# A change to a kernel

A Trainium2 kernel in raw Bass. Each change is traced through the code before it is run; then its result is given, and at the end why.

## The inputs

The reference program's inputs, by name, type and shape:

~~~text
L0_attn_x: float32 [2, 2048, 256]
L0_attn_norm_w: float32 [256]
L0_attn_in_proj_w: float32 [1024, 256]
L0_attn_conv_w: float32 [512, 4]
L0_attn_conv_b: float32 [512]
L0_attn_x_proj_w: float32 [48, 512]
L0_attn_dt_proj_w: float32 [512, 16]
L0_attn_dt_proj_b: float32 [512]
L0_attn_A_log: float32 [512, 16]
L0_attn_D: float32 [512]
L0_attn_out_proj_w: float32 [256, 512]
L0_ffn_w1_w: float32 [1024, 256]
L0_ffn_w1_s: float32 [1024]
L0_ffn_w2_w: float32 [1024, 256]
L0_ffn_w2_s: float32 [1024]
L0_ffn_h1_w: float32 [1024, 1024]
L0_ffn_h1_s: float32 [1024]
L0_ffn_h2_w: float32 [1024, 1024]
L0_ffn_h2_s: float32 [1024]
L0_ffn_w3_w: float32 [256, 1024]
L0_ffn_w3_s: float32 [256]
~~~

## The kernel

This version passes the check below. Parts that the changes do not touch are left out, as marked.

~~~python
from contextlib import ExitStack
import concourse.bass as bass
from concourse import mybir
ALU = mybir.AluOpType
ACT = mybir.ActivationFunctionType
AX = mybir.AxisListType
F32 = mybir.dt.float32
F32R = mybir.dt.float32r
I32 = mybir.dt.int32
P = 128
T = 256
TT = T // P
LN_EPS = 1e-5
RMS_EPS = 1.1920928955078125e-07
LN_EXP = "natural_log_exp_and_others"
class Steps:
    def __init__(self, sem, names):
        self.sem, self.names = sem, list(names)
        self.per_chunk = len(self.names)
    def at(self, chunk, name):
        return chunk * self.per_chunk + (2 * self.per_chunk + self.names.index(name) + 1)
    def piece(self, chunk, index):
        return chunk * (16 * self.per_chunk) + index * 16 + (2 * self.per_chunk + 1) * 16
def build(nc, x, in_proj, x_proj, dt_proj, out_proj, w1, w2, h1, h2, w3, cols, w3_s, out):
    B, L, DM = x.shape
    R, DI = dt_proj.shape
    N = (x_proj.shape[1] - R) // 2
    HID = w1.shape[1]
    CONV = 4
    DT, KM, HM = DI // P, DM // P, HID // P
    CHUNKS = B * L // T
    PER_SEQ = L // T
    assert B == 2 and PER_SEQ % 2 == 0 and N % 2 == 0 and (DT, KM, HM, TT) == (4, 2, 8, 2) and DM == T
    at, col_at = 0, {}
# ... lines 35 to 42 left out
    with ctx:
# ... lines 44 to 66 left out
        u_ext = sb("u_ext", [P, DT, CONV - 1 + T])
# ... lines 68 to 70 left out
        X = [sb(f"X{i}", [P, DT, T]) for i in range(2)]
        xdbl = sb("xdbl", [XC, T])
        CT = [sb(f"CT{i}", [P, TT, N]) for i in range(2)]
        e_sp = sb("e_sp", [P, DT, T])
        hn = e_sp[:, 0:2, :]
        hT = e_sp[:, 2:4, :]
# ... lines 77 to 82 left out
        LOADS, PER_LOAD = 8, N // 8
        Bs = sb("Bs", [P, 2, PER_LOAD, T])
        b_rows = nc.dram_tensor("b_rows", [2, N * T], F32, kind="Internal")
        acc = sb("acc", [P, TT, DI])
        S = [sb(f"S{i}", [P, DT, T]) for i in range(3)]
# ... lines 88 to 91 left out
        carry = sb("carry", [P, N, DT])
        first_decay = sb("first_decay", [P, N, DT])
        carried = sb("carried", [P, N, DT])
        zeros = sb("zeros", [P, DT])
# ... lines 96 to 99 left out
        xf_hi = sb("xf_hi", [P, KM, T], F32R)
        Rw = sb("Rw", [P, HM, T])
        Ghi = sb("Ghi", [P, HM, T], F32R)
        Glo = sb("Glo", [P, HM, T], F32R)
        xf_lo = sb("xf_lo", [P, KM, T], F32R)
# ... lines 105 to 117 left out
        dA = [pb(f"dA{i}", [P, 2, T]) for i in range(2)]
        sT = [pb(f"sT{i}", [P, DI]) for i in range(TT)]
        hP = [pb(f"hP{i}", [P, 2, T]) for i in range(2)]
        fP = [pb(f"fP{i}", [P, 2, T]) for i in range(2)]
        def c_(name, i, n=1):
# ... lines 123 to 129 stand in the diff
        acc_vec = Steps(sem("acc_vec"), [f"y{t}_{n}" for n in range(N) for t in range(TT)])
        tail_vec = Steps(sem("tail_vec"),
                         ["y_d0", "y_d1", "yz0", "yz1", "o_add", "o_stats", "o_aggr", "x_stats", "x_aggr", "xf_lo"] + [f"b{m}" for i in B_ORDER for m in (2 * i, 2 * i + 1)])
# ... lines 133 to 139 stand in the diff
        tail_act = Steps(sem("tail_act"),
                         ["o_base", "o_norm", "xf", "xf_hi"] + [f"a{m}" for m in range(HM)]
                         + ["silu1", "silu0", "hi0_1", "hi0_0"] + [f"h1_{m}" for m in range(HM - 1)]
                         + ["gelu1_0", f"h1_{HM - 1}", "hi1_0", "gelu1_1", "hi1_1"])
        end_act = Steps(sem("end_act"), [f"h2_{m}" for m in range(HM - 1)]
                        + ["gelu2_0", f"h2_{HM - 1}", "hi2_0", "gelu2_1", "hi2_1", "w3", "norm"])
        head_pe = Steps(sem("head_pe"), ["hT", "z0", "z1", "u0", "u1", "xp", "cT", "d0", "d1"])
        turn_pe = Steps(sem("turn_pe"), [f"t{t}_{n}" for n in range(N) for t in range(TT)])
        tail_pe = Steps(sem("tail_pe"),
                        ["yT0", "yT1", "out", "xfT"] + [f"a{i}" for i in range(HM // 2)] + [f"b{i}" for i in B_ORDER]
                        + [f"h1_{m}" for m in range(HM)])
        end_pe = Steps(sem("end_pe"), [f"h2_{m}" for m in range(HM)] + ["w3"])
        head_pool = Steps(sem("head_pool"), ["first_rate", "X"])
# ... lines 153 to 180 left out
        carry_clear = sem("carry_clear")
# ... lines 182 to 189 left out
        def iterate(engine, body):
# ... lines 191 to 193 left out
            with engine.Fori(0, CHUNKS // 2 - 2) as j:
                body(j * 2 + 2, 0, scan=True, head=True, tail=True, end=True,
                     seq_start=(j * 2 == PER_SEQ - 2), j=j)
                body(j * 2 + 3, 1, scan=True, head=True, tail=True, end=True,
                     head_seq_start=(j * 2 == PER_SEQ - 4))
# ... lines 199 to 219 left out
        def ring(par, use):
            return fP[(par + USES.index(use)) % 2]
        def last_reader(c, use, tail=True, end=True):
# ... lines 223 to 246 left out
        def _(sp):
# ... lines 248 to 276 left out
            def body(c, par, scan=False, head=False, tail=False, end=False, prepare=False,
# ... lines 278 to 317 left out
                if head and not (isinstance(c, int) and c + 2 >= CHUNKS):
                    sp.wait_ge(head_act.sem, head_act.at(c + 1, "hn"))
# ... lines 320 to 329 left out
        def _(pool):
            start(pool, head_ln, tail_ln, end_ln, head_pool, carry_pool, scan_pool, tail_pool, end_pool)
            pool.memset(carry[:, :, :], 0.0).then_inc(carry_clear, 1)
            pool.memset(zeros[:, :], 0.0).then_inc(carry_clear, 1)
            for i, v in enumerate(CONSTS):
                pool.memset(consts[:, i, :], v).then_inc(carry_clear, 1)
            pool.wait_ge(carry_clear, 2 + len(CONSTS))
# ... lines 337 to 363 left out
            def front(c, par, n):
# ... lines 365 to 367 left out
                if n == 0:
                    pool.wait_ge(head_pool.sem, head_pool.at(c, "X"))
# ... lines 370 to 378 left out
            def carry_in(c, half, first):
                rows = slice(half * N // 2, (half + 1) * N // 2)
                def clear():
                    pool.wait_ge(head_act.sem, head_act.at(c, "first_decay"))
                    pool.wait_ge(carry_act.sem, carry_act.at(c - 1, f"h{(half + 1) * N // 2 - 1}"))
                    pool.wait_ge(scan_pool.sem, scan_pool.at(c - 1, f"dBu{(half + 1) * N // 2 - 1}"))
                    none = zeros[:, None, :].broadcast_to([P, N // 2, DT])
                    pool.tensor_tensor(carried[:, rows, :], none, none, ALU.add).then_inc(carry_pool.sem, 1)
                def decayed():
                    pool.wait_ge(head_act.sem, head_act.at(c, "first_decay"))
                    pool.wait_ge(carry_act.sem, carry_act.at(c - 1, f"h{(half + 1) * N // 2 - 1}"))
                    pool.wait_ge(scan_pool.sem, scan_pool.at(c - 1, f"dBu{(half + 1) * N // 2 - 1}"))
                    pool.tensor_tensor(carried[:, rows, :], carry[:, rows, :], first_decay[:, rows, :],
                                       ALU.mult).then_inc(carry_pool.sem, 1)
                if isinstance(first, bool):
                    if first:
                        clear()
                    else:
                        decayed()
                else:
                    with pool.If(first):
                        clear()
                    with pool.Else():
                        decayed()
                pool.wait_ge(carry_pool.sem, carry_pool.at(c, ("low", "high")[half]))
            def head_step(h, hp, hs, first):
                if hs == 3:
                    pool.wait_ge(head_vec.sem, head_vec.at(h, "x_aggr"))
                    normal(head_ln, h, "", hmv, hsm, 0)
                if hs == 4:
                    r1, m, q, r2 = hsm[:, 0, :], hsm[:, 5, :], hsm[:, 6, :], hsm[:, 9, :]
                    pool.tensor_tensor(q, r1, r1, ALU.mult).then_inc(head_ln.sem, 1)
                    pool.wait_ge(head_ln.sem, head_ln.at(h, "q1"))
                    pool.tensor_tensor(q, q, hmv[:, :, 1], ALU.mult).then_inc(head_ln.sem, 1)
                    pool.wait_ge(head_ln.sem, head_ln.at(h, "q2"))
                    pool.tensor_tensor(q, q, rms_eps, ALU.add).then_inc(head_ln.sem, 1)
                    root(head_ln, h, ["w2", "h2", "g2", "s2", "sw2", "n2", "r2"], q, hsm[:, 7, :], hsm[:, 8, :], r2)
                    pool.tensor_tensor(hsm[:, 10, :], r1, r2, ALU.mult).then_inc(head_ln.sem, 1)
                    pool.wait_ge(head_ln.sem, head_ln.at(h, "r12"))
                    pool.tensor_tensor(hsm[:, 11, :], m, hsm[:, 10, :], ALU.mult).then_inc(head_ln.sem, 1)
                    pool.wait_ge(head_ln.sem, head_ln.at(h, "nmr"))
                    pool.wait_ge(tail_act.sem, tail_act.at(h - 2, "o_base"))
                    pool.tensor_tensor(mr[hp][:, :, :], hsm[:, 0:2, :],
                                       zeros[:, 0:2 * TT].rearrange("p (a t) -> p a t", t=TT),
                                       ALU.add).then_inc(head_ln.sem, 1)
                if hs == 28:
                    pool.wait_ge(head_vec.sem, head_vec.at(h, "delta"))
                    pool.wait_ge(carry_pool.sem, carry_pool.at(h - 1, "high"))
                    pool.wait_ge(A_made, 2)
                    pool.tensor_tensor(first_decay[:, :, :], A[:, :].rearrange("p (d n) -> p n d", n=N),
                                       delta[hp][:, None, :, 0].broadcast_to([P, N, DT]),
# ... lines 430 to 436 stand in the diff
                pool.wait_ge(act_steps.sem, act_steps.at(c, name))
                return pool.tensor_tensor(Glo[:, rows, :], Rw[:, rows, :], Ghi[:, rows, :].bitcast(F32), ALU.subtract)
            def tail_step(f, fp, hs):
                if hs in (5, 8):
                    s, row = ("o", 0) if hs == 5 else ("x", 6)
                    pool.wait_ge(tail_vec.sem, tail_vec.at(f, f"{s}_aggr"))
                    normal(tail_ln, f, f"{s}_", tmv, tsm, row)
                if hs == 7:
                    pool.wait_ge(tail_act.sem, tail_act.at(f, "o_norm"))
                    pool.wait_ge(out_stored.sem, out_stored.at(f - 2, "landed"))
                    pool.tensor_tensor(x1[fp][:, :, :], xt[:, :, :], o[:, :, :], ALU.add).then_inc(tail_pool.sem, 1)
                if hs == 20:
                    low_part(tail_act, f, "hi0_1", 1).then_inc(tail_pool.sem, 1)
                if hs == 22:
                    low_part(tail_act, f, "hi0_0", 0).then_inc(tail_pool.sem, 1)
            def end_step(g, gp, hs):
                if hs in (0, 1):
                    low_part(tail_act, g, f"hi1_{hs}", hs).then_inc(end_pool.sem, 1)
                if hs in (12, 13):
                    low_part(end_act, g, f"hi2_{hs - 12}", hs - 12).then_inc(end_pool.sem, 1)
                if hs == 16:
                    pool.wait_ge(end_act.sem, end_act.at(g, "w3"))
                    pool.wait_ge(late_in, 16 * LATE)
                    pool.tensor_tensor(o[:, :, :], o[:, :, :], s_3[:, None, :].broadcast_to([P, TT, DM]),
# ... lines 461 to 464 left out
                if hs == 20:
                    pool.wait_ge(end_act.sem, end_act.at(g, "norm"))
                    pool.tensor_tensor(x1[gp][:, :, :], x1[gp][:, :, :], o[:, :, :], ALU.add).then_inc(end_pool.sem, 1)
            def body(c, par, scan=False, head=False, tail=False, end=False, prepare=False,
                     seq_start=None, head_seq_start=None, j=None):
                for hs in range(HALVES):
                    n = hs // 2
                    if scan and hs == 9:
# ... lines 473 to 483 stand in the diff
                    if head and hs >= HALVES - 2:
                        front(c + 1, 1 - par, hs - (HALVES - 2))
            iterate(pool, body)
        @block.tensor
        def _(pe):
            start(pe, head_pe, turn_pe, tail_pe, end_pe, tail_piece_used, end_piece_used)
# ... lines 490 to 496 left out
            def split_products(dst, w, cols_, hi, lo, ks, used, landed, chunk, piece, second=None):
                last = len(ks) - 1
                if piece is not None and second is not None:
                    pe.wait_ge(*second)
                for j, i in enumerate(ks if piece is None else range(len(ks))):
                    if piece is None:
                        if second is not None and j == len(ks) // 2:
                            pe.wait_ge(*second)
                        pe.matmul(dst, w[:, i, cols_], hi[:, i, :], start=(j == 0), stop=False)
                        mm = pe.matmul(dst, w[:, i, cols_], lo[:, i, :], start=False, stop=(j == last))
                    else:
# ... lines 508 to 511 left out
                        mm = pe.matmul(dst, part, lo[:, i, :].bitcast(F32), start=False, stop=(i == last))
                        if i % 2 == 1:
                            mm.then_inc(used.sem, 1)
                if piece is not None:
# ... lines 516 to 518 left out
            def turn(c, par, n, t):
# ... lines 520 to 525 left out
                for d in range(DT):
# ... lines 527 to 529 left out
            def head_step(h, hp, hs):
                if hs == 8:
                    pe.wait_ge(head_act.sem, head_act.at(h, "hn"))
                    pe.wait_ge(head_vec.sem, head_vec.at(h - 1, "delta"))
                    for k in range(KM):
                        for t in range(TT):
                            mm = pe.transpose(hP[0][:, k, t * P:(t + 1) * P], hn[:, t, k * P:(k + 1) * P],
                                              ident[:, :])
                    mm.then_inc(head_pe.sem, 1)
                if 10 <= hs < 14:
                    q = hs - 10
                    if q == 0:
                        pe.wait_ge(head_act.sem, head_act.at(h, "hT"))
                    elif q >= 2:
                        pe.wait_ge(head_act.sem, head_act.at(h, ("z0", "z1")[q - 2]))
                    for d in range(2):
                        m = (2 * q + d + DT) % (2 * DT)
                        mm = products(hP[(q + 1) % 2][:, d, :], lambda k: w_in[:, k, m * P:(m + 1) * P],
                                      lambda k: hT[:, k, :], KM)
                    mm.then_inc(head_pe.sem, 1)
                if hs == 20:
                    pe.wait_ge(head_act.sem, head_act.at(h, "silu1"))
                    products(hP[1][0:XC, 0, :], lambda k: w_x[:, k, :], lambda k: uc[hp][:, k, :],
                             DT).then_inc(head_pe.sem, 1)
                if hs == 22:
                    pe.wait_ge(head_act.sem, head_act.at(h, "dtx"))
                    for t in range(TT):
                        mm = pe.transpose(hP[1][:, 1, t * XC:(t + 1) * XC], xdbl[:, t * P:(t + 1) * P],
                                          ident[0:XC, 0:XC])
                    mm.then_inc(head_pe.sem, 1)
                    for q in range(2):
                        if q == 1:
                            pe.wait_ge(head_act.sem, head_act.at(h, "ct"))
                        for d in range(2):
                            m = 2 * q + d
                            mm = pe.matmul(hP[q][:, d, :], w_dt[:, m * P:(m + 1) * P], dtx, start=True, stop=True)
                        mm.then_inc(head_pe.sem, 1)
            def branch(f, fp, which, i, stream):
# ... lines 568 to 577 left out
                mm.then_inc(tail_pe.sem, 1)
            def hidden1(f, fp, m, stream):
# ... lines 580 to 586 left out
                split_products(ring(1 - fp, f"h1_{m}")[:, 0, :], w_h1, slice(m * P, (m + 1) * P), Ghi, Glo,
                               [(k + HM // 2) % HM for k in range(HM)],
                               tail_piece_used, tail_piece_in, f, piece if stream else None, second).then_inc(tail_pe.sem, 1)
# ... lines 590 to 621 left out
            def tail_step(f, fp, hs):
                if hs == 2:
                    for i in range(2):
                        steps, chunk, name = last_reader(f + 1, f"yT{i}")
                        pe.wait_ge(steps.sem, steps.at(chunk, name))
                        for t in range(TT):
                            pe.wait_ge(acc_vec.sem, acc_vec.at(f, f"y{t}_{N - 1}"))
                            for d in range(2):
                                mm = pe.transpose(ring(1 - fp, f"yT{i}")[:, d, t * P:(t + 1) * P],
                                                  acc[:, t, (2 * i + d) * P:(2 * i + d + 1) * P], ident[:, :])
                        mm.then_inc(tail_pe.sem, 1)
                if hs == 3:
                    pe.wait_ge(tail_vec.sem, tail_vec.at(f, "yz1"))
                    steps, chunk, name = last_reader(f + 1, "out")
                    pe.wait_ge(steps.sem, steps.at(chunk, name))
                    for t in range(TT):
                        mm = products(ring(1 - fp, "out")[:, t, :], lambda k: z[fp][:, k, t * P:(t + 1) * P],
                                      lambda k: w_out[:, k, :], DT)
                    mm.then_inc(tail_pe.sem, 1)
                if hs == 12:
                    pe.wait_ge(tail_act.sem, tail_act.at(f, "xf"))
                    steps, chunk, name = last_reader(f + 1, "xfT")
                    pe.wait_ge(steps.sem, steps.at(chunk, name))
                    for k in range(KM):
                        for t in range(TT):
                            mm = pe.transpose(ring(1 - fp, "xfT")[:, k, t * P:(t + 1) * P],
                                              o[:, t, k * P:(k + 1) * P], ident[:, :])
                    mm.then_inc(tail_pe.sem, 1)
                parts = {15: (0, (0, 1)), 16: (0, (2, 3)), 17: (1, B_ORDER[:2]), 20: (1, B_ORDER[2:])}
                if hs in parts:
                    which, some = parts[hs]
                    with pe.If(some_lo[0] != 0):
                        for i in some:
                            branch(f, fp, which, i, True)
                    with pe.Else():
                        for i in some:
                            branch(f, fp, which, i, False)
                if 24 <= hs < 31:
                    some = (hs - 24,) if hs < 30 else (HM - 2, HM - 1)
                    with pe.If(some_lo[0] != 0):
                        for m in some:
                            hidden1(f, fp, m, True)
                    with pe.Else():
                        for m in some:
                            hidden1(f, fp, m, False)
            def end_step(g, gp, hs, tail):
                if 3 <= hs < 11:
                    with pe.If(some_lo[0] != 0):
                        hidden2(g, gp, hs - 3, True, tail)
                    with pe.Else():
                        hidden2(g, gp, hs - 3, False, tail)
                if hs == 14:
                    with pe.If(some_lo[0] != 0):
                        last_product(g, gp, True, tail)
                    with pe.Else():
                        last_product(g, gp, False, tail)
            def body(c, par, scan=False, head=False, tail=False, end=False, prepare=False,
                     seq_start=None, head_seq_start=None, j=None):
                for hs in range(HALVES):
# ... lines 681 to 683 left out
                    if tail and n == 0:
                        turn(c - 1, 1 - par, N - 1, hs % 2)
                    if tail and hs == 3:
                        tail_step(c - 1, 1 - par, hs)
                    if end:
                        end_step(c - 2, par, hs, tail)
                    if tail and hs != 3:
                        tail_step(c - 1, 1 - par, hs)
                    if head:
                        head_step(c + 1, 1 - par, hs)
                    if prepare and hs == HALVES - 1:
                        pe.wait_ge(late_in, 16 * LATE)
                    for s in stages_at(c, hs - 1):
                        pe.wait_ge(stage_marked, s + 1)
                        for i in range(2):
                            mm = pe.matmul(counts, ones[:, :], staging[s % 3][:, i * 2 * T:(i + 1) * 2 * T],
                                           start=(s == 0 and i == 0), stop=(s == len(STAGES) - 1 and i == 1))
                        mm.then_inc(stage_counted, 1)
                    if isinstance(c, int) and c == 1 and hs == 0:
# ... lines 703 to 706 left out
        def _(act):
            start(act, head_act, decay_act, carry_act, tail_act, end_act, b_stored, b_in[0], b_in[1])
# ... lines 709 to 711 left out
            act.preload_act_table_set(LN_EXP)
            act.activation(A[:, :], c_("A_log", 0, DT * N), ACT.Exp).then_inc(A_made, 1)
# ... lines 714 to 716 left out
            def round_stage(s):
                w, src, k = STAGES[s]
                n = SC // src.shape[1]
                act.wait_ge(stage_in[s % 3], 16 * (s // 3 + 1))
# ... lines 721 to 728 stand in the diff
                    act.wait_ge(scan_vec.sem, scan_vec.at(c, f"{read}{n - 1}"))
                else:
                    act.wait_ge(scan_vec.sem, scan_vec.at(c - 1, f"{read}{N - 1}"))
                for i in range(2):
                    d = 2 * half + i
                    a = act.activation(dA[half][:, i, 1:], delta[par][:, d, 1:], ACT.Exp,
                                       scale=A[:, d * N + n:d * N + n + 1])
                a.then_inc(decay_act.sem, 1)
            def keep(c, par, n):
                act.wait_ge(scan_vec.sem, scan_vec.at(c, f"d23_{n}"))
                act.copy(carry[:, n, :], S[slot(par, n)][:, :, T - 1]).then_inc(carry_act.sem, 1)
            def store_B(h, hp):
                act.wait_ge(head_act.sem, head_act.at(h, "dtx"))
                for landed in b_in:
                    act.wait_ge(landed.sem, landed.piece(h - 2, LOADS // 2 - 1))
                act.dma_start(b_rows[hp, :].rearrange("(n t) -> n t", n=N), xdbl[0:N, :]).then_inc(b_stored.sem, 16)
            def load_B(h, hp, q):
                if q == 0:
                    act.wait_ge(b_stored.sem, b_stored.at(h, "landed"))
                last = (q + 1) * PER_LOAD - 1 - 2 * PER_LOAD
                if last >= 0:
                    act.wait_ge(scan_pool.sem, scan_pool.at(h, f"dBu{last}"))
                else:
                    act.wait_ge(scan_pool.sem, scan_pool.at(h - 1, f"dBu{N + last}"))
                row = b_rows[hp, q * PER_LOAD * T:(q + 1) * PER_LOAD * T]
                act.dma_start(Bs[:, q % 2, :, :].rearrange("p n t -> p (n t)"),
                              row.partition_broadcast(P)).then_inc(b_in[q % 2].sem, 16)
            def normed(dst, src, sm, r):
                for t in range(TT):
# ... lines 758 to 764 stand in the diff
                if hs == 9:
                    act.wait_ge(head_pe.sem, head_pe.at(h, "hT"))
# ... lines 767 to 772 stand in the diff
                        act.wait_ge(tail_pe.sem, tail_pe.at(h - 2, "out"))
                    act.wait_ge(head_pe.sem, head_pe.at(h, f"z{q}"))
# ... lines 775 to 782 stand in the diff
                    act.wait_ge(head_act.sem, head_act.at(h, "u1"))
                    for d in range(DT):
                        u = hP[(d // 2 + 1) % 2][:, d % 2, :]
                        a = act.activation(u, u, ACT.Identity,
                                           scale=c_("conv_w", d * CONV + CONV - 1), bias=c_("conv_b", d))
                    a.then_inc(head_act.sem, 1)
                if hs == 21:
# ... lines 790 to 792 left out
                    act.copy(xdbl[:, :], hP[1][0:XC, 0, :]).then_inc(head_act.sem, 1)
                if hs == 22:
                    store_B(h, hp)
                if hs == 22:
                    act.wait_ge(head_pe.sem, head_pe.at(h, "cT"))
                    act.wait_ge(acc_vec.sem, acc_vec.at(h - 2, f"y{TT - 1}_{N - 1}"))
                    act.copy(CT[hp][:, :, :], hP[1][:, 1, 0:TT * XC].rearrange("p (t n) -> p t n", t=TT)[:, :, AT_C:XC])\
                       .then_inc(head_act.sem, 1)
                if hs in (23, 24):
                    q = hs - 23
                    act.wait_ge(head_pe.sem, head_pe.at(h, f"d{q}"))
                    for i in range(2):
                        d = 2 * q + i
                        act.activation(delta[hp][:, d, :], hP[q][:, i, :], ACT.Relu, bias=c_("dt_b", d))
                        a = act.activation(hP[q][:, i, :], hP[q][:, i, :], ACT.Abs, bias=c_("dt_b", d))
                    a.then_inc(head_act.sem, 1)
                if hs == 24:
                    act.wait_ge(head_act.sem, head_act.at(h, "v1"))
                    for q in range(2):
                        a = act.activation(hP[q][:, :, :], hP[q][:, :, :], ACT.Exp, scale=-1.0)
# ... lines 813 to 818 stand in the diff
                        a = act.activation(hP[q][:, :, :], hP[q][:, :, :], ACT.Ln, bias=1.0)
                    a.then_inc(head_act.sem, 1)
            def silus(h, hp, f, fp, head, tail):
                if tail:
                    act.wait_ge(tail_act.sem, tail_act.at(f, f"a{HM - 1}"))
                    for i in (1, 0):
                        half = slice(i * HM // 2, (i + 1) * HM // 2)
                        act.activation(Rw[:, half, :], Rw[:, half, :], ACT.Silu).then_inc(tail_act.sem, 1)
                if head:
                    act.wait_ge(head_vec.sem, head_vec.at(h, "tap2"))
                    for q in range(2):
                        act.activation(uc[hp][:, 2 * q:2 * q + 2, :], hP[(q + 1) % 2][:, :, :],
                                       ACT.Silu).then_inc(head_act.sem, 1)
                    act.wait_ge(head_act.sem, head_act.at(h, "z1"))
                    act.activation(z[hp][:, :, :], z[hp][:, :, :], ACT.Silu).then_inc(head_act.sem, 1)
                act.preload_act_table_set(LN_EXP)
            def tail_step(f, fp, hs):
                if hs == 2:
                    act.wait_ge(xt_in.sem, xt_in.at(f, "landed"))
                    act.wait_ge(end_pool.sem, end_pool.at(f - 2, "sum"))
                    normed(o, xt, mr[fp], 0).then_inc(tail_act.sem, 1)
                if hs == 6:
                    act.wait_ge(tail_ln.sem, tail_ln.at(f, "o_nmr"))
                    normed(o, o, tsm, 0).then_inc(tail_act.sem, 1)
                if hs == 10:
                    act.wait_ge(tail_ln.sem, tail_ln.at(f, "x_nmr"))
                    normed(o, x1[fp], tsm, 6).then_inc(tail_act.sem, 1)
                if hs == 14:
                    act.wait_ge(tail_pe.sem, tail_pe.at(f, "xfT"))
                    act.copy(xfT_hi, ring(1 - fp, "xfT")[:, :, :]).then_inc(tail_act.sem, 1)
                if hs in (16, 17):
                    if hs == 16:
                        act.wait_ge(end_pool.sem, end_pool.at(f - 1, "lo2_1"))
                    for i in (2 * hs - 32, 2 * hs - 31):
                        act.wait_ge(tail_pe.sem, tail_pe.at(f, f"a{i}"))
                        for t in range(2):
                            m = 2 * i + t
                            act.activation(Rw[:, m, :], ring(1 - fp, f"a{i}")[:, t, :], ACT.Copy,
                                           scale=c_("w1_s", m)).then_inc(tail_act.sem, 1)
                if hs in (20, 22):
                    half = 1 if hs == 20 else 0
                    rows = slice(half * HM // 2, (half + 1) * HM // 2)
                    if hs == 20:
                        act.wait_ge(end_pe.sem, end_pe.at(f - 1, "w3"))
                    act.wait_ge(tail_vec.sem, tail_vec.at(f, f"b{(half + 1) * HM // 2 - 1}"))
                    act.copy(Ghi[:, rows, :], Rw[:, rows, :]).then_inc(tail_act.sem, 1)
                if 25 <= hs < 32:
                    m = hs - 25
# ... lines 867 to 879 stand in the diff
            def gelu(c, steps, done, half):
                rows = slice(half * HM // 2, (half + 1) * HM // 2)
                act.wait_ge(steps.sem, steps.at(c, done))
                act.activation(Rw[:, rows, :], Rw[:, rows, :], ACT.Gelu).then_inc(steps.sem, 1)
            def round_half(c, steps, done, half):
                rows = slice(half * HM // 2, (half + 1) * HM // 2)
                act.wait_ge(steps.sem, steps.at(c, done))
# ... lines 887 to 892 stand in the diff
                if 4 <= hs < 12:
                    m = hs - 4
                    if m == 0:
                        act.wait_ge(end_pool.sem, end_pool.at(g, "lo1_1"))
                    if m == HM - 1:
                        gelu(g, end_act, f"h2_{HM // 2 - 1}", 0)
                    scaled(g, end_act, end_pe, f"h2_{m}", m, ring(gp, f"h2_{m}"), c_("h2_s", m))
                if hs == 11:
                    round_half(g, end_act, "gelu2_0", 0)
                    gelu(g, end_act, f"h2_{HM - 1}", 1)
                    act.preload_act_table_set(LN_EXP)
                if hs == 15:
                    act.wait_ge(end_pe.sem, end_pe.at(g, "w3"))
                    act.copy(o[:, :, :], ring(gp, "w3")[:, :, :]).then_inc(end_act.sem, 1)
# ... lines 907 to 909 left out
            def body(c, par, scan=False, head=False, tail=False, end=False, prepare=False,
                     seq_start=None, head_seq_start=None, j=None):
                for hs in range(HALVES):
# ... lines 913 to 915 left out
                    if tail and hs == 0:
# ... lines 917 to 921 left out
                    if head and hs >= HALVES - 2:
                        front(c + 1, 1 - par, 0, hs % 2)
                    if end:
                        end_step(c - 2, par, hs)
# ... lines 926 to 932 stand in the diff
                        round_stage(s)
            iterate(act, body)
        @block.vector
        def _(dve):
            start(dve, head_vec, scan_vec, acc_vec, tail_vec, end_vec)
# ... lines 938 to 964 left out
            def gather(c, par, n, t):
                dve.wait_ge(turn_pe.sem, turn_pe.at(c, f"t{t}_{n}"))
                y, w = acc[:, t, :], CT[par][:, t, n:n + 1]
                if n == 0:
                    dve.wait_ge(head_act.sem, head_act.at(c, "ct"))
                    dve.wait_ge(tail_pe.sem, tail_pe.at(c - 1, "yT1"))
                    a = dve.tensor_scalar(y, sT[t][:, :], w, None, ALU.mult)
                else:
# ... lines 973 to 994 stand in the diff
                        dve.wait_ge(head_act.sem, head_act.at(h, "cbase"))
                    else:
                        dve.wait_ge(head_vec.sem, head_vec.at(h, f"tap{k - 1}"))
                    for d in range(DT):
                        u = hP[(d // 2 + 1) % 2][:, d % 2, :]
                        a = dve.scalar_tensor_tensor(u, u_ext[:, d, k:k + T], c_("conv_w", d * CONV + k), u,
                                                     ALU.mult, ALU.add)
                    a.then_inc(head_vec.sem, 1)
                if hs == 25:
                    dve.wait_ge(head_act.sem, head_act.at(h, "e"))
                    for q in range(2):
                        a = dve.tensor_scalar(X[hp][:, 2 * q:2 * q + 2, :], hP[q][:, :, :], 1.0, -1.0, ALU.add, ALU.add)
                    a.then_inc(head_vec.sem, 1)
                    dve.wait_ge(head_vec.sem, head_vec.at(h, "t1"))
                    for q in range(2):
                        a = dve.tensor_tensor(X[hp][:, 2 * q:2 * q + 2, :], hP[q][:, :, :],
                                              X[hp][:, 2 * q:2 * q + 2, :], ALU.subtract)
                    a.then_inc(head_vec.sem, 1)
                if hs == 27:
                    dve.wait_ge(head_act.sem, head_act.at(h, "l"))
                    for q in range(2):
                        a = dve.tensor_tensor(hP[q][:, :, :], hP[q][:, :, :], X[hp][:, 2 * q:2 * q + 2, :], ALU.add)
                    a.then_inc(head_vec.sem, 1)
                    dve.wait_ge(head_vec.sem, head_vec.at(h, "log1p"))
                    for q in range(2):
                        d = delta[hp][:, 2 * q:2 * q + 2, :]
                        a = dve.tensor_tensor(d, hP[q][:, :, :], d, ALU.add)
                    a.then_inc(head_vec.sem, 1)
            def split_input(f, fp):
                dve.wait_ge(tail_act.sem, tail_act.at(f, "xf_hi"))
                dve.tensor_tensor(xfT_lo, ring(1 - fp, "xfT")[:, :, :], xfT_hi.bitcast(F32),
                                  ALU.subtract).then_inc(tail_vec.sem, 1)
            def tail_step(f, fp, hs, head):
                if hs == 2:
                    for i in range(2):
                        dve.wait_ge(tail_pe.sem, tail_pe.at(f, f"yT{i}"))
                        for d in (2 * i, 2 * i + 1):
                            y = ring(1 - fp, f"yT{i}")[:, d % 2, :]
                            a = dve.scalar_tensor_tensor(y, uc[fp][:, d, :], c_("D", d), y, ALU.mult, ALU.add)
                        a.then_inc(tail_vec.sem, 1)
                    for i in range(2):
                        dve.wait_ge(tail_vec.sem, tail_vec.at(f, f"y_d{i}"))
                        dve.tensor_tensor(z[fp][:, 2 * i:2 * i + 2, :], ring(1 - fp, f"yT{i}")[:, :, :],
                                          z[fp][:, 2 * i:2 * i + 2, :], ALU.mult).then_inc(tail_vec.sem, 1)
                if hs == 5:
                    dve.wait_ge(tail_act.sem, tail_act.at(f, "o_base"))
                    dve.wait_ge(tail_pe.sem, tail_pe.at(f, "out"))
                    dve.tensor_tensor(o[:, :, :], ring(1 - fp, "out")[:, :, :], o[:, :, :],
                                      ALU.add).then_inc(tail_vec.sem, 1)
                    dve.wait_ge(tail_vec.sem, tail_vec.at(f, "o_add"))
                    stats(tail_vec, f, ("o_stats", "o_aggr"), o, tstat, tmv)
                if hs == 8:
                    dve.wait_ge(tail_pool.sem, tail_pool.at(f, "x1"))
                    stats(tail_vec, f, ("x_stats", "x_aggr"), x1[fp], tstat, tmv)
                if hs in (19, 21):
                    for i in B_ORDER[hs - 19:hs - 17]:
                        dve.wait_ge(tail_act.sem, tail_act.at(f, f"silu{2 * i // (HM // 2)}"))
                        dve.wait_ge(tail_pe.sem, tail_pe.at(f, f"b{i}"))
                        for t in range(2):
                            m = 2 * i + t
                            dve.scalar_tensor_tensor(Rw[:, m, :], ring(1 - fp, f"b{i}")[:, t, :], c_("w2_s", m),
                                                     Rw[:, m, :], ALU.mult, ALU.mult).then_inc(tail_vec.sem, 1)
            def end_step(g, gp, hs):
# ... lines 1058 to 1060 left out
            def body(c, par, scan=False, head=False, tail=False, end=False, prepare=False,
                     seq_start=None, head_seq_start=None, j=None):
                for hs in range(HALVES):
# ... lines 1064 to 1066 left out
                    if hs % 2 == 0:
                        if scan and n >= 2:
                            gather(c, par, n - 2, 1)
                        if tail and n == 0:
                            gather(c - 1, 1 - par, N - 2, 1)
                    else:
                        if scan and n >= 1:
                            gather(c, par, n - 1, 0)
                        if tail and n == 0:
                            gather(c - 1, 1 - par, N - 1, 0)
                            gather(c - 1, 1 - par, N - 1, 1)
                    if tail and hs == 15:
                        split_input(c - 1, 1 - par)
                    if end:
                        end_step(c - 2, par, hs)
# ... lines 1082 to 1088 stand in the diff
                        mark_stage(s)
                    if isinstance(c, int) and c == 0 and hs == HALVES - 1:
                        dve.wait_ge(stage_counted, len(STAGES))
                        dve.tensor_reduce(inexact[:, 0:1], counts, AX.X, ALU.add).then_inc(flag_set, 1)
# ... lines 1093 to 1096 left out
def kernel(**inputs):
# ... lines 1098 to 1106 left out
    arrays = {
        "x": a[A + "x"],
        "in_proj": a[A + "in_proj_w"].T, "x_proj": a[A + "x_proj_w"].T,
        "dt_proj": a[A + "dt_proj_w"].T, "out_proj": a[A + "out_proj_w"].T,
        "w1": a[F + "w1_w"].T, "w2": a[F + "w2_w"].T,
        "h1": a[F + "h1_w"].T, "h2": a[F + "h2_w"].T, "w3": a[F + "w3_w"].T,
        "cols": _np.concatenate([tiles(a[k]) for k in (
            A + "conv_w", A + "conv_b", A + "dt_proj_b", A + "D", A + "A_log", A + "norm_w",
            F + "w1_s", F + "w2_s", F + "h1_s", F + "h2_s")], axis=1),
# ... lines 1116 to 1125 left out
~~~

## The check

Each version is built for the chip and then run in the instruction-level simulator with its race detector on. The run must end, and the outputs must be finite and agree with the reference within bounds. A version can fail by a data race, a semaphore race, a deadlock, NaN or inf, wrong values, a read of memory that it has not written, or a refusal by the build. The simulator fills memory that was never written with NaN and refuses most reads of bytes that still belong to an earlier tile. The race detector takes semaphore waits and drains, with what follows from them, as order. Queue order serves between TensorE's matmuls and transposes, except in the row-tile case below; on another engine it does not order a compute instruction's write after an earlier compute instruction's read, whatever the distance. It also counts as data races, when nothing orders them, two engines on one PSUM bank and 32-partition quadrant, reads included; two matmuls from different row tiles of one tiling mode into one bank and quadrant; and two Pool instructions in which different Q7 cores both read or both write the same 16 partitions, the cores being counted from each operand's start partition. A wait on an engine's compute instruction covers its earlier compute instructions. Most reads of SBUF or PSUM bytes last written under another tensor's name are refused, padding included.

## Change 1, to the kernel above

~~~diff
--- before.py
+++ after.py
@@ -123,7 +123,7 @@
             return col[:, col_at[name] + i:col_at[name] + i + n]
         B_ORDER = [(i + HM // 4) % (HM // 2) for i in range(HM // 2)]
         head_vec = Steps(sem("head_vec"),
-                         ["x_stats", "x_aggr", "halo", "tap0", "tap1", "tap2",
+                         ["x_stats", "x_aggr", "tap0", "tap1", "tap2",
                           "t1", "res", "log1p", "delta"])
         scan_vec = Steps(sem("scan_vec"),
                          [f"{k}{n}" for n in range(N) for k in ("d01_", "d23_")])
@@ -133,7 +133,7 @@
         end_vec = Steps(sem("end_vec"),
                         ["stats", "aggr"])
         head_act = Steps(sem("head_act"),
-                         ["hn", "hT", "z0", "z1", "u0", "u1", "cbase", "silu0", "silu1",
+                         ["hn", "hT", "halo", "z0", "z1", "u0", "u1", "cbase", "silu0", "silu1",
                           "zs", "dtx", "ct", "v0", "v1", "e", "l", "first_decay"])
         decay_act = Steps(sem("decay_act"), [f"{k}{n}" for n in range(N) for k in ("e01_", "e23_")])
         carry_act = Steps(sem("carry_act"), [f"h{n}" for n in range(N)])
@@ -430,7 +430,7 @@
                                        ALU.mult).then_inc(head_pool.sem, 1)
                     pool.tensor_tensor(X[hp][:, :, :], delta[hp][:, :, :], uc[hp][:, :, :],
                                        ALU.mult).then_inc(head_pool.sem, 1)
-                if hs == 30:
+                if hs == 29:
                     carry_in(h, 0, first)
             def low_part(act_steps, c, name, half):
                 rows = slice(half * HM // 2, (half + 1) * HM // 2)
@@ -473,11 +473,13 @@
                         carry_in(c, 1, False if seq_start is None else seq_start)
                     if end and hs in (1, 13):
                         end_step(c - 2, par, hs)
+                    if tail and hs in (5, 7):
+                        tail_step(c - 1, 1 - par, hs)
                     if scan and hs % 2 == 1 and n + 2 < N:
                         front(c, par, n + 2)
                     if end and hs not in (1, 13):
                         end_step(c - 2, par, hs)
-                    if tail:
+                    if tail and hs not in (5, 7):
                         tail_step(c - 1, 1 - par, hs)
                     if head:
                         head_step(c + 1, 1 - par, hs, prepare if head_seq_start is None else head_seq_start)
@@ -721,8 +723,6 @@
                 act.copy(w[:, k:k + n, :], staging[s % 3].rearrange("p (k n) -> p k n", k=n)).then_inc(stage_hi, 1)
             def front(c, par, n, half):
                 if half == 0 and n == 0:
-                    act.wait_ge(head_pool.sem, head_pool.at(c, "first_rate"))
-                    act.activation(first_decay[:, :, :], first_decay[:, :, :], ACT.Exp).then_inc(head_act.sem, 1)
                     act.wait_ge(gaps_zero, 2)
                 read = ("d01_", "d23_")[half]
                 if n >= 1:
@@ -758,7 +758,26 @@
                     a = act.activation(dst[:, t, :], src[:, t, :], ACT.Identity,
                                        scale=sm[:, r, t:t + 1], bias=sm[:, r + 1, t:t + 1])
                 return a
-            def head_step(h, hp, hs):
+            def halo(h, first):
+                ahead, last = u_ext[:, :, 0:CONV - 1], u_ext[:, :, T:T + CONV - 1]
+                def clear():
+                    act.wait_ge(carry_clear, 2)
+                    act.wait_ge(head_vec.sem, head_vec.at(h - 1, "tap2"))
+                    act.copy(ahead, zeros[:, :, None].broadcast_to([P, DT, CONV - 1])).then_inc(head_act.sem, 1)
+                def shift():
+                    act.wait_ge(head_vec.sem, head_vec.at(h - 1, "tap2"))
+                    act.copy(ahead, last).then_inc(head_act.sem, 1)
+                if isinstance(first, bool):
+                    if first:
+                        clear()
+                    else:
+                        shift()
+                else:
+                    with act.If(first):
+                        clear()
+                    with act.Else():
+                        shift()
+            def head_step(h, hp, hs, first):
                 if hs == 6:
                     act.wait_ge(head_ln.sem, head_ln.at(h, "nmr12"))
                     normed(hn, xh, hsm, 10).then_inc(head_act.sem, 1)
@@ -767,6 +786,8 @@
                     for k in range(KM):
                         a = act.activation(hT[:, k, :], hP[0][:, k, :], ACT.Copy, scale=c_("norm_w", k))
                     a.then_inc(head_act.sem, 1)
+                if hs == 10:
+                    halo(h, first)
                 if hs in (11, 12):
                     q = hs - 11
                     if q == 0:
@@ -775,8 +796,6 @@
                     act.copy(z[hp][:, 2 * q:2 * q + 2, :], hP[(q + 1) % 2][:, :, :]).then_inc(head_act.sem, 1)
                 if hs in (13, 14):
                     q = hs - 13
-                    if q == 0:
-                        act.wait_ge(head_vec.sem, head_vec.at(h, "halo"))
                     act.wait_ge(head_pe.sem, head_pe.at(h, f"u{q}"))
                     act.copy(u_ext[:, 2 * q:2 * q + 2, CONV - 1:], hP[(q + 1) % 2][:, :, :]).then_inc(head_act.sem, 1)
                 if hs == 14:
@@ -813,6 +832,9 @@
                     a.then_inc(head_act.sem, 1)
                 if hs in (24, 28):
                     load_B(h, hp, (hs - 24) // 4)
+                if hs == 29:
+                    act.wait_ge(head_pool.sem, head_pool.at(h, "first_rate"))
+                    act.activation(first_decay[:, :, :], first_decay[:, :, :], ACT.Exp).then_inc(head_act.sem, 1)
                 if hs == 26:
                     act.wait_ge(head_vec.sem, head_vec.at(h, "res"))
                     for q in range(2):
@@ -867,13 +889,6 @@
                     if m == 0:
                         act.wait_ge(tail_pool.sem, tail_pool.at(f, "lo0_0"))
                     scaled(f, tail_act, tail_pe, f"h1_{m}", m, ring(1 - fp, f"h1_{m}"), c_("h1_s", m))
-                if hs == 31:
-                    m = HM - 1
-                    gelu(f, tail_act, f"h1_{HM // 2 - 1}", 0)
-                    scaled(f, tail_act, tail_pe, f"h1_{m}", m, ring(1 - fp, f"h1_{m}"), c_("h1_s", m))
-                    round_half(f, tail_act, "gelu1_0", 0)
-                    gelu(f, tail_act, f"h1_{m}", 1)
-                    act.preload_act_table_set(LN_EXP)
             def scaled(c, steps, products, name, m, bank, scale):
                 act.wait_ge(products.sem, products.at(c, name))
                 act.activation(Rw[:, m, :], bank[:, 0, :], ACT.Copy, scale=scale).then_inc(steps.sem, 1)
@@ -887,6 +902,13 @@
                 act.copy(Ghi[:, rows, :], Rw[:, rows, :]).then_inc(steps.sem, 1)
             def end_step(g, gp, hs):
                 if hs == 0:
+                    m = HM - 1
+                    gelu(g, tail_act, f"h1_{HM // 2 - 1}", 0)
+                    scaled(g, tail_act, tail_pe, f"h1_{m}", m, ring(gp, f"h1_{m}"), c_("h1_s", m))
+                    round_half(g, tail_act, "gelu1_0", 0)
+                    gelu(g, tail_act, f"h1_{m}", 1)
+                    act.preload_act_table_set(LN_EXP)
+                if hs == 1:
                     round_half(g, tail_act, "gelu1_1", 1)
                 if hs == 12:
                     round_half(g, end_act, "gelu2_1", 1)
@@ -926,7 +948,7 @@
                     if tail:
                         tail_step(c - 1, 1 - par, hs)
                     if head:
-                        head_step(c + 1, 1 - par, hs)
+                        head_step(c + 1, 1 - par, hs, prepare if head_seq_start is None else head_seq_start)
                     if hs == 18:
                         silus(c + 1, 1 - par, c - 1, 1 - par, head, tail)
                     for s in stages_at(c, hs):
@@ -973,22 +995,10 @@
                     dve.wait_ge(acc_vec.sem, acc_vec.at(c, f"y{t}_{n - 1}"))
                     a = dve.scalar_tensor_tensor(y, sT[t][:, :], w, y, ALU.mult, ALU.add)
                 a.then_inc(acc_vec.sem, 1)
-            def head_step(h, hp, hs, first):
+            def head_step(h, hp, hs):
                 if hs == 3:
                     dve.wait_ge(xh_in.sem, xh_in.at(h, "landed"))
                     stats(head_vec, h, ("x_stats", "x_aggr"), xh, hstat, hmv)
-                if hs == 10:
-                    ahead, last = u_ext[:, :, 0:CONV - 1], u_ext[:, :, T:T + CONV - 1]
-                    if isinstance(first, bool):
-                        if first:
-                            dve.memset(ahead, 0.0).then_inc(head_vec.sem, 1)
-                        else:
-                            dve.tensor_copy(ahead, last).then_inc(head_vec.sem, 1)
-                    else:
-                        with dve.If(first):
-                            dve.memset(ahead, 0.0).then_inc(head_vec.sem, 1)
-                        with dve.Else():
-                            dve.tensor_copy(ahead, last).then_inc(head_vec.sem, 1)
                 if hs in (15, 16, 17):
                     k = hs - 15
                     if k == 0:
@@ -1082,7 +1092,7 @@
                     if tail:
                         tail_step(c - 1, 1 - par, hs, head)
                     if head:
-                        head_step(c + 1, 1 - par, hs, prepare if head_seq_start is None else head_seq_start)
+                        head_step(c + 1, 1 - par, hs)
                     if prepare and hs == HALVES - 1:
                         dve.wait_ge(late_in, 16 * LATE)
                     for s in stages_at(c, hs):
~~~

### Trace

1. Hunks in order.
 - `head_vec` drops "halo"; `head_act` gains "halo" after "hT".
 - Pool: `carry_in(c, 0)` moves from hs 30 to 29 (`carried`, `carry_pool`).
 - Pool: `tail_step` at hs 5 and 7 now precedes `front(c, par, n + 2)`.
 - ACT `front`: the `first_rate` wait and the Exp on `first_decay` leave; they reappear in `head_step` at hs 29.
 - ACT gains `halo(h, first)` at hs 10 (`u_ext`, `zeros`, `carry_clear`, `tap2`); the "halo" wait at hs 13 goes.
 - ACT `tail_step` hs 31 block (gelu1_0, h1_7, hi1_0, gelu1_1) moves to `end_step` hs 0; hi1_1 moves from hs 0 to hs 1. Banks `fP`, buffers `Rw`, `Ghi`.
 - ACT `head_step` call gains the flag; DVE loses its halo code and the flag.

2. Does the `head_act` order match the list? hs 6 gives hn, hs 9 hT, hs 10 halo, hs 11 and 12 z0 and z1, hs 13 and 14 u0 and u1. That is the list's order, one increment per name, and both arms of the If add exactly one. `first_decay` at hs 29 follows "l" at hs 26. `head_vec` then starts x_stats, x_aggr, tap0, which matches DVE at hs 3 and hs 15 to 17.

3. `halo` on the first chunk: `act.wait_ge(carry_clear, 2)` stands before reading `zeros`. Pool's first two increments are the memsets of `carry` and `zeros`; the constants follow on the same engine. A count of 2 is reached only after `zeros` is filled. `head_vec.at(-1, "tap2")` is -per + 2·per + index + 1, an offset that `Steps` provides for; the body of `start` is left out.

4. Does `shift` read `u_ext[:, :, T:T+3]` before chunk h-1's copy is in? It waits for tap2 of h-1; tap0 waited for cbase, and cbase waited for u1. The read is ordered.
 Does u0 of chunk h overwrite columns 256 to 258 while `shift` still reads them, now that the "halo" wait is gone? ACT waits for `head_pe.at(h, "u0")`; PE at q = 2 waits for `head_act.at(h, "z0")`; z0 is issued after halo on ACT, and that wait covers earlier ACT work. The path halo → z0 → PE u0 → ACT copy closes it. tap0 waits for cbase, later than halo, so the reads of columns 0 to 2 are also ordered.

5. `first_decay`: Pool at hs 28 issues the product and first_rate. ACT at hs 29 waits for it and applies Exp. Pool at hs 29 waits for `head_act.at(h, "first_decay")`. Is there a cycle? ACT before that point needs h1_m products from PE, DVE's "res", and scans; Pool's fronts end at hs 27 (n = 13, front 15), so Pool owes nothing to the scans at hs 29. `carry_in(c+1, 0)` waits for h7 and dBu7 of c, which come well before hs 29 of the same body. No cycle appears.

6. Pool hs 5 and 7 ahead of the front: hs 5 waits for o_aggr from DVE hs 5. DVE up to there needs scans to about n = 2, whose dBu2 came from Pool hs 1; front 3 came at hs 3. hs 7 waits for o_norm from ACT hs 6, which needs lo1_1 (Pool hs 1, after ACT hi1_1 at hs 1) and h2 products. None needs the front delayed at hs 5 or 7. Closed on the printed lines.

7. Moved gelu block, step order. Body c-1 at hs 31 ends f = c-2 with h1_6. Body c hs 0 has g = c-2: gelu1_0, h1_7, hi1_0, gelu1_1; hs 1: hi1_1; hs 2: o_base of c-1. That is the order of `tail_act`. Pool's low parts at hs 0 and 1 wait for hi1_0 and hi1_1, which come in time. `Ghi` is rewritten only after the wait for `tail_pe` h1_7, the last reader.

8. Which bank does the moved line read? Old: `ring(1 - fp, f"h1_{m}")` in `tail_step(c - 1, 1 - par)`. New: `ring(gp, f"h1_{m}")` in `end_step(c - 2, par)`.
 Take f = 2. Its tail runs in body 3 with par = 1, so fp = 0. PE in `hidden1` writes `ring(1 - fp, "h1_7")` = `ring(1, "h1_7")` = `fP[(1 + k) % 2]`, k being the index in `USES`.
 Its end runs in body 4 with par = 0, so gp = 0. ACT reads `ring(0, "h1_7")` = `fP[k % 2]`. That is the other bank. For f = 3: fp = 1, PE writes `ring(0)`, ACT reads `ring(1)`. Wrong again; every chunk is affected. The neighbouring `ring(gp, "h2_...")` is right because h2 is written during body par, whereas h1_7 was written one body earlier.

9. Who owns the other bank? `USES` is left out; the names seen are yT0, yT1, out, xfT, four a, four b, eight h1, eight h2, w3: 29, an odd count, which fits the parity shift in `ring` keeping an alternation across bodies. Then h1_6 sits in the bank wrongly read, and yT0 of the next body, the first use there, writes that same bank.

10. Does anything order ACT's h1_7 read (body 4, hs 0) before PE's yT0 transposes (body 4, hs 2)? PE waits for `last_reader(f + 1, "yT0")`, which under that alternation is the reader of h1_6, an ACT step before gelu1_0 and h1_7. It also waits for `acc_vec` y_15 of the preceding chunk, from DVE hs 1; that rests on turns of N-1 and scans whose decays ACT issued in body 3. No printed wait passes through the new h1_7 step. yT1 would wait for h1_7, but it comes after yT0. So ACT's read and PE's write of one bank, same quadrants, are unordered. The Trainium skill's PSUM page says such a pair is not arbitrated but raises a collision, and asks for semaphores by bank.

11. Without the race the values would also be wrong: `Rw[:, 7, :]` would take the h1_6 product scaled by the h1_7 scale. That is finite.

12. Weighing: halo, first_decay and the Pool reordering close. The moved h1_7 evacuation reads the wrong `fP` bank on every chunk, and that bank is handed to yT0 without a wait on this read. With the race detector on, the unordered ACT read against PE write is expected first; wrong values are the alternative should the unseen `last_reader` happen to order it.

Verdict before the run: it fails with a data race (chance of passing: 4 in 100).

### Result

The version failed with a data race.

~~~text
PsumBankConflict: PSUM bank conflict (core 0): Activation READ(fP0) and the earlier PE WRITE(fP0) both use PSUM bank 6, partitions 0-31, and nothing orders them: the earlier instruction is PE instruction #610 and engine Activation is only synchronized with PE instructions through #602.
Prior Instruction I-4396 :  PE Matmult out=[dt.float32@fP0_set+384:[[512, 128], [1, 128]]] in=[dt.float32@ident_set:[[128, 128], [1, 128]], dt.float32@acc_set+640:[[1024, 128], [1, 128]]] start_tensor_calc=True stop_tensor_calc=True is_transpose=True tile_size=(128, 128) tile_position=(0, 0)  update:S[tail_pe]++1
Current Instruction I-12663 : ACT Activation wait:S[tail_pe]>=R[Activation_tmp_12660] out=[dt.float32@Rw_set+1792:[[2048, 128], [1, 256]]] in=[dt.float32@fP0_set:[[512, 128], [1, 256]], 0, dt.float32@col_set+117:[[126, 128], [1, 1]], 0] func=ActivationFunctionType.Copy  update:S[tail_act]++1
~~~

## Trying a fix

Steps 8 to 10 found it: the Activation read of `fP0` is `h1_7`'s evacuation, the `Rw_set+1792` write; PE #610, `fP0_set+384`, ends yT0's transposes, and ACT is synchronized only through #602. The call must name `ring(1 - gp, ...)`; the other moved lines name no bank.

~~~diff
--- before.py
+++ after.py
@@ -905,5 +905,5 @@
                     m = HM - 1
                     gelu(g, tail_act, f"h1_{HM // 2 - 1}", 0)
-                    scaled(g, tail_act, tail_pe, f"h1_{m}", m, ring(gp, f"h1_{m}"), c_("h1_s", m))
+                    scaled(g, tail_act, tail_pe, f"h1_{m}", m, ring(1 - gp, f"h1_{m}"), c_("h1_s", m))
                     round_half(g, tail_act, "gelu1_0", 0)
                     gelu(g, tail_act, f"h1_{m}", 1)
~~~

ACT then reads the bank that `hidden1` wrote, after its `tail_pe` wait, and `yT1`, the next writer of that bank, likely waits for this step through `last_reader`. No count or buffer changes. The remaining risk is a second fault that the race hid: the new `carry_clear` wait on ACT, the halo move, or left-out lines that assume the old placement of `gelu1_1` or `first_decay`. The trace closes the printed paths, so passing is likelier. Chance of passing: 80 in 100.

The patched version passed the check.

The run confirms that reading `ring(1 - gp, ...)` removes the conflict, and no second fault showed; a chip did not run the patched version. The patch cures the fault, adds no wait and gives up no part of the change. That `yT1` waits for this read through `last_reader` stays a guess at left-out lines. The halo, `first_decay` and Pool hunks were not tested alone.

## Why change 1 failed

A chunk keeps its parity from `tail_step(c - 1, 1 - par, hs)` to `end_step(c - 2, par, hs)`, so gp equals fp, and `ring` turns the other parity into the other bank. The moved call passed `gp` where PE had written with `1 - fp`. Before its write PE waits for what `last_reader` names; that body is left out, but the wait is likely for the last reader of the right bank. Before the change, `ring(1 - fp, ...)` named the bank that PE had filled, and that wait, likely, covered its read.

The fault is real on a chip. The Trainium skill's PSUM page says that such accesses, when they overlap in time, are not arbitrated but raise an error, and that the reader mostly gets wrong data; even without overlap `Rw[:, 7, :]` would not take the h1_7 product.

The trace in hindsight. The forecast was right. Step 8 decided it, by carrying f = 2 and f = 3 through both bodies and finding the opposite bank each time. Step 10 named the very pair, ACT's h1_7 read against PE's yT0 transposes, and the message confirms it.

Steps 9 and 10 rested on left-out lines: `USES` and `last_reader` are not printed, so the count of 29 and the identity of the last reader were inferred. The result settles that yT0 uses the misread bank and that nothing orders the pair. That h1_6 sat in that bank, and step 11's finite wrong values, were not shown by a run.

The patched version lacks the wrong bank of steps 8 and 11 and keeps all the moves of steps 2 to 7; it passed with them in place.

To carry over. When a read of a parity-indexed PSUM ring moves to a later loop stage, evaluate the index at writer and reader for one concrete chunk. If the banks differ, the values are wrong, and the waits made for the right bank need not order the read.
